# A change to a kernel

A Trainium2 kernel in raw Bass. Each change is traced through the code before it is run; then its result is given, and at the end why.

## The inputs

From the reference program:

~~~python
kernel_name = 'mk_vit_tower_cls_d1_tok_img1024_r4_6b4f64'
~~~

The reference program's inputs, by name, type and shape:

~~~text
x: float32 [16, 3, 96, 96]
cls_tok: float32 [1, 1, 256]
L0_tok_W: float32 [256, 768]
L0_tok_b: float32 [256]
L0_tok_cls_token: float32 [1, 1, 256]
L0_tok_pos_embedding: float32 [1, 37, 256]
L0_attn_wq: float32 [256, 256]
L0_attn_wk: float32 [256, 256]
L0_attn_wv: float32 [256, 256]
L0_attn_wo: float32 [256, 256]
L0_ffn_W1: float32 [1024, 256]
L0_ffn_b1: float32 [1024]
L0_ffn_W2: float32 [256, 1024]
L0_ffn_b2: float32 [256]
L0_ffn_scale: float32 []
~~~

## The kernel

This version passes the check below. Parts that the changes do not touch are left out, as marked.

~~~python
from contextlib import ExitStack
import numpy as np
import concourse.bass as bass
from concourse import mybir
F32 = mybir.dt.float32
F32R = mybir.dt.float32r
ALU = mybir.AluOpType
ACT = mybir.ActivationFunctionType
P = 128
B, CH, IMG, PATCH = 16, 3, 96, 16
NPATCH = (IMG // PATCH) ** 2
S = NPATCH + 2
D = 256
KD = CH * PATCH * PATCH
HID = 1024
EPS = 1e-5
KC, DC, HC = KD // P, D // P, HID // P
HALVES = 2
HB = B // HALVES
HT = HB * S
GROUP_IMAGES = (3, 3, 2)
GH = len(GROUP_IMAGES)
NG = HALVES * GH
GT = max(GROUP_IMAGES) * S
BLOCKS = (P, P, HT - 2 * P)
RANK = 4
PIECES = 3
PK = KC // PIECES
NROWS = 3 + 1 + NPATCH
LO_ROWS = 64
BANK = 512
WARM = 10
OFF_BLOCK = 1e30
C_ID = 0
C_ATT = C_ID + P
C_PM = C_ATT + 3
C_GM = C_PM + HB
C_IM = C_GM + HB
C_SE = C_IM + RANK
C_SP = C_SE + 1
C_IND = C_SP + 1
NCONST = C_IND + GT
# ... lines 43 to 61 left out
def images_of(g):
    return sum(GROUP_IMAGES[:g % GH]), GROUP_IMAGES[g % GH]
def span(g):
    b0, nb = images_of(g)
    return slice(b0 * S, (b0 + nb) * S), nb * S
def build(nc, x_t, w_t, rows, consts, wq, wk, wv_t, wo_t, w1_t, w2_t, b1_t, b2_t, scale, out_t):
    ctx = ExitStack()
    with ctx:
        def sb(name, shape, dt=F32):
            return ctx.enter_context(nc.sbuf_tensor(name, shape, dt))
        def sem(name):
            return ctx.enter_context(nc.semaphore(name))
        scratch = nc.dram_tensor("scratch", [B, D, S], F32, kind="Internal").ap()
# ... lines 75 to 101 left out
        xn = sb("xn", [GT, NG, D])
        stats = sb("stats", [GT, 4, GH, 6])
# ... lines 104 to 106 left out
        amat = sb("amat", [P, DC, D])
        xT = sb("xT", [P, HALVES, DC, HT])
# ... lines 109 to 113 left out
        rsum = sb("rsum", [GT, NG])
        rinv = sb("rinv", [GT, NG])
        pT = sb("pT", [GT, NG, GT])
        oT = sb("oT", [P, HALVES, DC, HT])
        o2T = sb("o2T", [P, HALVES, DC, HT])
        h2 = sb("h2", [GT, NG, D])
        h2T = xT
        x2T = w[:, :, :].rearrange("p k d -> p (k d)")[:, 0:HALVES * DC * HT].rearrange(
            "p (h c t) -> p h c t", h=HALVES, c=DC)
        x2_hi = sb("x2_hi", [P, HALVES, DC, HT], F32R)
# ... lines 124 to 132 left out
        even1 = sb("even1", [P, DC, P])
# ... lines 134 to 144 left out
        bank = [ctx.enter_context(nc.psum_tensor(f"bank{i}", [P, BANK], F32)) for i in range(8)]
        def tok_bank(g):
            return bank[g % GH]
        def xT_bank(half, c):
            return bank[((3, 4), (1, 2))[half][c]]
        def t_bank(half, c):
            return bank[((5, 6), (3, 4))[half][c]]
        def v_bank(g):
            return bank[(7, 0, 6, 5, 0, 7)[g]]
        def score_bank(g):
            return bank[(3, 4, 5, 1, 2, 6)[g]]
        pT_bank = score_bank
        def oT_bank(g):
            return bank[(7, 0, 6, 3, 4, 5)[g]]
        def o2T_bank(half, c):
            return bank[((3, 4), (2, 6))[half][c]]
        def y_bank(g):
            return bank[(5, 0, 7, 2, 6, 0)[g]]
        def hid_bank(k):
            return bank[(1, 3, 4, 5)[k % 4]]
        end_bank = (bank[2], bank[6])
        even_bank, odd_bank = bank[0], bank[7]
        ld_w = [sem(f"ld_tok_w{i}") for i in range(PIECES)]
        ld_x = [sem(f"ld_x{i}") for i in range(HALVES * PIECES)]
# ... lines 169 to 172 left out
        st_o = [sem(f"st_o{i}") for i in range(HALVES)]
# ... lines 174 to 178 left out
        pe_tok, pe_amat, pe_xT, pe_T, pe_v, pe_s, pe_pT, pe_oT, pe_o2T, pe_y = (
            sem(n) for n in ("pe_tok", "pe_amat", "pe_xT", "pe_T", "pe_v", "pe_s", "pe_pT", "pe_oT", "pe_o2T", "pe_y"))
        pe_x2T, pe_h2T, pe_p, pe_ev, pe_e4, pe_f1, pe_g, pe_out, pe_f2 = (
            sem(n) for n in ("pe_x2T", "pe_h2T", "pe_p", "pe_ev", "pe_e4", "pe_f1", "pe_g", "pe_out", "pe_f2"))
        h_ready, var_ready, rstd_ready, xn_ready, amat_ready, xT_ready, tT_ready, v_ready = (
            sem(n) for n in ("h_ready", "var_ready", "rstd_ready", "xn_ready", "amat_ready", "xT_ready",
                             "tT_ready", "v_ready"))
        sc_ready, exp_ready, pr_ready, pT_ready, oT_ready, o2T_ready, h2_ready = (
            sem(n) for n in ("sc_ready", "exp_ready", "pr_ready", "pT_ready", "oT_ready", "o2T_ready", "h2_ready"))
        x2T_first, x2T_second, x2hi_first, x2hi_second, x2lo_ready, h2T_ready, phi_ready, pm_ready, ev_ready, odd1_ready, even1_ready, even2_ready, odd2_ready, e4_ready, gelu_ready, gs_ready, gm_ready, out_ready = (
            sem(n) for n in ("x2T_first", "x2T_second", "x2hi_first", "x2hi_second", "x2lo_ready", "h2T_ready", "phi_ready", "pm_ready", "ev_ready",
                             "odd1_ready", "even1_ready", "even2_ready", "odd2_ready", "e4_ready",
                             "gelu_ready", "gs_ready", "gm_ready", "out_ready"))
        init_done, dve_chain, warm_ready = sem("init_done"), sem("dve_chain"), sem("warm_ready")
        def factors(half, first, c):
            return x2T[:, half, c, :].rearrange("p (b s) -> p s b", s=S)[:, first:first + 2 * RANK - 1:2, :]
        def inner(t):
            return t.unsqueeze(2).to_broadcast([P, RANK, 4, HB])
        def outer(t):
            return t.unsqueeze(1).to_broadcast([P, RANK, RANK, HB])
        def four(t):
            return t.rearrange("p (i r b) -> p i r b", i=RANK, b=HB)
        block = ctx.enter_context(nc.Block())
        @block.sync
        def _(sync):
# ... lines 204 to 215 left out
            for i in range(PIECES):
                k = slice(PK * i, PK * (i + 1))
                sync.dma_start(xr[:, 1, k, :], x_t[1, :, k, :]).then_inc(ld_x[PIECES + i], 16)
            sync.dma_start(wv_sb[:, :, :], wv_t).then_inc(ld_wv, 16)
            sync.dma_start(w1[:, :, :], w1_t).then_inc(ld_w1, 16)
            sync.dma_start(wo_sb[:, :, :], wo_t).then_inc(ld_wo, 16)
            sync.dma_start(w2[:, :, :], w2_t).then_inc(ld_w2, 16)
            sync.dma_start(b1_sb[:, :], b1_t).then_inc(ld_vec, 16)
            sync.dma_start(b2_sb[:, :], b2_t).then_inc(ld_vec, 16)
            sync.dma_start(scale_sb[:, :], scale.to_broadcast([P, 1])).then_inc(ld_vec, 16)
            for half in range(HALVES):
                for n, (b0, b1) in enumerate(((0, sum(GROUP_IMAGES[:2])), (sum(GROUP_IMAGES[:2]), HB))):
                    sync.wait_ge(oT_ready, GH * half + n + 2)
                    for c in range(DC):
                        sync.dma_start(scratch[HB * half + b0:HB * half + b1, P * c:P * (c + 1), :]
                                       .rearrange("b e q -> e b q"),
                                       oT[:, half, c, b0 * S:b1 * S].rearrange("p (b q) -> p b q", q=S))\
                            .then_inc(st_o[half], 16)
                sync.wait_ge(st_o[half], 16 * 2 * DC)
                back = scratch[HB * half:HB * (half + 1), :, :].rearrange("b e q -> (b e q)")
                sync.dma_start(o2[half][:, 0:2, :], back[0:2 * P * D].rearrange("(o r d) -> r o d", o=2, d=D))\
                    .then_inc(ld_o[half], 16)
                sync.dma_start(o2[half][0:BLOCKS[2], 2, :], back[2 * P * D:HT * D].rearrange("(r d) -> r d", d=D))\
                    .then_inc(ld_o[half], 16)
            for half in range(HALVES):
                for c in range(DC):
                    sync.wait_ge(out_ready, half * DC + c + 1)
                    sync.dma_start(out_t[c, :, half * HT:(half + 1) * HT], outT[:, half, c, :]).then_inc(st_out, 16)
            sync.wait_ge(st_out, 16 * HALVES * DC)
        @block.gpsimd
        def _(pool):
# ... lines 247 to 269 left out
        def _(act):
            act.wait_ge(init_done, 1)
            nc.scalar.activation(warm[0:1, 0:1], expo[0:1, 0:1], ACT.Exp)
            def x_high(i):
                act.wait_ge(ld_x[i], 16)
                half, k = i // PIECES, slice(PK * (i % PIECES), PK * (i % PIECES + 1))
                nc.scalar.copy(x_hi[:, half, k, :], xr[:, half, k, :]).then_inc(xhi_done, 1)
            def w_high(i):
                for landed in (ld_w0 if i == 0 else ld_w[i:i + 1]):
                    act.wait_ge(landed, 16)
                k = slice(PK * i, PK * (i + 1))
                nc.scalar.copy(w_hi[:, k, :], w[:, k, :]).then_inc(whi_done, 1)
            def h_rows(g):
                n = span(g)[1]
                act.wait_ge(pe_tok, g + 1)
                nc.scalar.copy(h[0:n, g, :], tok_bank(g)[0:n, 0:D]).then_inc(h_ready, 1)
            def move_xT(half):
                act.wait_ge(pe_xT, DC * half + 1)
                nc.scalar.copy(xT[:, half, 0, :], xT_bank(half, 0)[:, 0:HT]).then_inc(xT_ready, 1)
            def move_v(g):
                n = span(g)[1]
                act.wait_ge(pe_v, g + 1)
                nc.scalar.copy(v[0:n, g, :], v_bank(g)[0:n, 0:D]).then_inc(v_ready, 1)
            def exps(g):
                n = span(g)[1]
                act.wait_ge(sc_ready, g + 1)
                nc.scalar.activation(pr[0:n, g, 0:n], sc[0:n, g, 0:n], ACT.Exp, bias=negmax[0:n, g:g + 1],
                                     scale=-1.0, accum_out=rsum[0:n, g:g + 1]).then_inc(exp_ready, 1)
            def move_oT(g):
                n = span(g)[1]
                act.wait_ge(pe_oT, g + 1)
                nc.scalar.copy(oT[:, g // GH, :, span(g)[0]], oT_bank(g)[:, 0:DC * n].rearrange("p (c t) -> p c t", c=DC))\
                    .then_inc(oT_ready, 1)
            def move_o2T(half, c):
                act.wait_ge(pe_o2T, DC * half + c + 1)
                nc.scalar.copy(o2T[:, half, c, :], o2T_bank(half, c)[:, 0:HT]).then_inc(o2T_ready, 1)
            def move_x2T(half):
                act.wait_ge(pe_x2T, DC * half + 1)
                nc.scalar.copy(x2_hi[:, half, 0, :], end_bank[0][:, 0:HT]).then_inc(x2hi_first, 1)
                nc.scalar.copy(x2T[:, half, 0, :], end_bank[0][:, 0:HT]).then_inc(x2T_first, 1)
            def first_factors(half):
                act.wait_ge(x2T_first, half + 1)
                act.wait_ge(x2T_second, half + 1)
                if half:
                    act.wait_ge(pe_p, half)
                    act.wait_ge(pe_ev, half)
                for c in range(DC):
                    nc.scalar.copy(four(odd1[:, c, :]), inner(factors(half, 2, c))).then_inc(odd1_ready, 1)
                for c in range(DC):
                    nc.scalar.copy(four(even1[:, c, :]), inner(factors(half, 1, c))).then_inc(even1_ready, 1)
            def move_h2T(half):
                for c in range(DC):
                    act.wait_ge(pe_h2T, DC * half + c + 1)
                    nc.scalar.copy(h2T[:, half, c, :], end_bank[c][:, 0:HT]).then_inc(h2T_ready, 1)
            def p_high(half):
                act.wait_ge(pe_p, half + 1)
                if half:
                    act.wait_ge(pm_ready, half)
                nc.scalar.copy(p_hi[:, :], odd_bank[:, 0:HT]).then_inc(phi_ready, 1)
            def gelus(half, ks):
                for k in ks:
                    act.wait_ge(pe_f1, HC * half + k + 1)
                    if half:
                        act.wait_ge(pe_g, 1)
                    nc.scalar.activation(gr[:, k, :], hid_bank(k)[:, 0:HT], ACT.Gelu,
                                         bias=b1_sb[:, k:k + 1]).then_inc(gelu_ready, 1)
            def w1_high(c):
                act.wait_ge(ld_w1, 16)
                nc.scalar.copy(w1_hi[:, c, :], w1[:, c, :]).then_inc(w1hi_done, 1)
            def w2_high(c):
                act.wait_ge(ld_w2, 16)
                k = slice(4 * c, 4 * c + 4)
                nc.scalar.copy(w2_hi[:, k, :], w2[:, k, :]).then_inc(w2hi_done, 1)
            for i in range(1, PIECES):
                w_high(i)
                x_high(i)
            w_high(0)
            for g in range(GH):
                x_high(PIECES + g)
                h_rows(g)
            move_xT(0)
            h_rows(3)
            w1_high(0)
            w1_high(1)
            w2_high(0)
            move_v(0)
            for g in range(GH):
                exps(g)
            move_v(1)
            move_v(2)
            w2_high(1)
            h_rows(4)
            h_rows(5)
            for g in range(GH):
                move_oT(g)
            move_xT(1)
            move_v(3)
            for g in range(GH, NG):
                exps(g)
            move_v(4)
            move_o2T(0, 0)
            move_v(5)
            nc.scalar.activation(warm[0:1, 1:2], expo[0:1, 0:1], ACT.Gelu)
            for g in range(GH, NG):
                move_oT(g)
# ... lines 375 to 377 left out
            move_o2T(1, 0)
            act.wait_ge(ld_vec, 48)
            gelus(0, range(6))
            move_h2T(0)
            gelus(0, range(6, 7))
            move_x2T(1)
            gelus(0, range(7, HC))
            first_factors(1)
            move_h2T(1)
            p_high(1)
            gelus(1, range(HC))
        @block.vector
        def _(dve):
            chained = [0]
            def then(instruction):
                chained[0] += 1
                instruction.then_inc(dve_chain, 1)
                dve.wait_ge(dve_chain, chained[0])
            def w_low(i):
                k = slice(PK * i, PK * (i + 1))
                for landed in (ld_w0 if i == 0 else ld_w[i:i + 1]):
                    dve.wait_ge(landed, 16)
                dve.wait_ge(whi_done, i if i else PIECES)
                nc.vector.tensor_tensor(w_lo[:, k, :], w[:, k, :], w_hi[:, k, :], ALU.subtract).then_inc(wlo_done, 1)
            def x_low(i):
                half, k = i // PIECES, slice(PK * (i % PIECES), PK * (i % PIECES + 1))
                dve.wait_ge(ld_x[i], 16)
                dve.wait_ge(xhi_done, i)
                nc.vector.tensor_tensor(x_lo[:, half, k, :], xr[:, half, k, :], x_hi[:, half, k, :],
                                        ALU.subtract).then_inc(xlo_done, 1)
            def norm_stats(n, rows_, ready, g):
                t, i = span(g)[1], g % GH
                dve.wait_ge(ready, g + 1)
                then(nc.vector.bn_stats(stats[0:t, n, i, :], rows_[0:t, g, :]))
                then(nc.vector.bn_aggr(mv[0:t, n, i, :], stats[0:t, n, i, :]))
                nc.vector.tensor_scalar(ve[0:t, n, i:i + 1], mv[0:t, n, i, 1:2], EPS, None, ALU.add)\
                    .then_inc(var_ready, 1)
            def norm_rows(n, rows_, g):
                t, i = span(g)[1], g % GH
                dve.wait_ge(rstd_ready, GH * n + i + 1)
                if n >= HALVES:
                    dve.wait_ge(pe_xT, DC * (n - 1))
                nc.vector.tensor_scalar(xn[0:t, g, :], rows_[0:t, g, :], mv[0:t, n, i, 0:1], rstd[0:t, n, i:i + 1],
                                        ALU.subtract, ALU.mult).then_inc(xn_ready, 1)
            def move_xT(half):
                dve.wait_ge(pe_xT, DC * half + DC)
                nc.vector.tensor_copy(xT[:, half, 1, :], xT_bank(half, 1)[:, 0:HT]).then_inc(xT_ready, 1)
            def move_o2T(half, c):
                dve.wait_ge(pe_o2T, DC * half + c + 1)
                nc.vector.tensor_copy(o2T[:, half, c, :], o2T_bank(half, c)[:, 0:HT]).then_inc(o2T_ready, 1)
            def move_T(half):
                for c in range(DC):
                    dve.wait_ge(pe_T, DC * half + c + 1)
                    nc.vector.tensor_copy(tT[:, half, c, :], t_bank(half, c)[:, 0:HT]).then_inc(tT_ready, 1)
            def masked_max(g):
                nb = images_of(g)[1]
                n = nb * S
                dve.wait_ge(pe_s, g + 1)
                nc.vector.tensor_tensor_reduce(
                    out=sc[0:n, g, 0:n].rearrange("p (b k) -> p b k", k=S),
                    in0=score_bank(g)[0:n, 0:n].rearrange("p (b k) -> p b k", k=S),
                    in1=con[0:n, C_ATT:C_ATT + nb].unsqueeze(2).to_broadcast([n, nb, S]),
                    scale=1.0, scalar=3e38, op0=ALU.add, op1=ALU.min,
                    accum_out=negmax[0:n, g:g + 1]).then_inc(sc_ready, 1)
            def softmax_end(g):
                n = span(g)[1]
                dve.wait_ge(exp_ready, g + 1)
                then(nc.vector.reciprocal(rinv[0:n, g:g + 1], rsum[0:n, g:g + 1]))
                nc.vector.tensor_scalar(pr[0:n, g, 0:n], pr[0:n, g, 0:n], rinv[0:n, g:g + 1], None,
                                        ALU.mult).then_inc(pr_ready, 1)
            def move_pT(g):
                n = span(g)[1]
                dve.wait_ge(pe_pT, g + 1)
                nc.vector.tensor_copy(pT[0:n, g, 0:n], pT_bank(g)[0:n, 0:n]).then_inc(pT_ready, 1)
            def residual(g):
                n = span(g)[1]
                dve.wait_ge(pe_y, g + 1)
                nc.vector.tensor_tensor(h2[0:n, g, :], y_bank(g)[0:n, 0:D], h[0:n, g, :], ALU.add)\
                    .then_inc(h2_ready, 1)
            def second_T(half):
                dve.wait_ge(pe_x2T, DC * half + DC)
                nc.vector.tensor_copy(x2_hi[:, half, 1, :], end_bank[1][:, 0:HT]).then_inc(x2hi_second, 1)
                nc.vector.tensor_copy(x2T[:, half, 1, :], end_bank[1][:, 0:HT]).then_inc(x2T_second, 1)
            def x2_low(half):
                for c in range(DC):
                    dve.wait_ge((x2T_first, x2T_second)[c], half + 1)
                    nc.vector.tensor_tensor(x2_lo[:, half, c, :], x2T[:, half, c, :], x2_hi[:, half, c, :],
                                            ALU.subtract).then_inc(x2lo_ready, 1)
            def factors_ready(half):
                dve.wait_ge(pe_ev, half + 1)
                then(nc.vector.tensor_scalar(ev_raw[:, :], even_bank[:, 0:D], scale_sb[:, 0:1], None, ALU.mult))
                then(nc.vector.tensor_copy(ev_hi[:, :], ev_raw[:, :]))
                nc.vector.scalar_tensor_tensor(out=ev[:, half, :], in0=ev_raw[:, :],
                                               scalar=con[:, C_SE:C_SE + 1], in1=ev_hi[:, :],
                                               op0=ALU.mult, op1=ALU.subtract).then_inc(ev_ready, 1)
# ... lines 473 to 481 left out
            def projection_parts(half):
                dve.wait_ge(phi_ready, half + 1)
                then(nc.vector.scalar_tensor_tensor(out=p_part[:, :], in0=odd_bank[:, 0:HT],
                                                    scalar=con[:, C_SP:C_SP + 1], in1=p_hi[:, :],
                                                    op0=ALU.mult, op1=ALU.subtract))
                nc.vector.tensor_tensor(
                    pm[:, half, :].rearrange("p (b s) -> p b s", s=S),
                    p_part[:, :].rearrange("p (b s) -> p b s", s=S),
                    con[:, C_PM:C_PM + HB].unsqueeze(2).to_broadcast([P, HB, S]), ALU.mult).then_inc(pm_ready, 1)
            def split_g(half, ks):
                for k in ks:
                    dve.wait_ge(gelu_ready, HC * half + k + 1)
                    if half:
                        dve.wait_ge(pe_out, 1)
                    then(nc.vector.tensor_copy(g_hi[:, k, :], gr[:, k, :]))
                    nc.vector.tensor_tensor(g_lo[:, k, :], gr[:, k, :], g_hi[:, k, :], ALU.subtract)\
                        .then_inc(gs_ready, 1)
# ... lines 499 to 512 left out
            def w1_low(c):
                dve.wait_ge(w1hi_done, c + 1)
                nc.vector.tensor_tensor(w1_lo[:, c, :], w1[:, c, :], w1_hi[:, c, :], ALU.subtract).then_inc(w1lo_done, 1)
            def w2_low(c):
                k = slice(4 * c, 4 * c + 4)
                dve.wait_ge(w2hi_done, c + 1)
                nc.vector.tensor_tensor(w2_lo[:, k, :], w2[:, k, :], w2_hi[:, k, :], ALU.subtract).then_inc(w2lo_done, 1)
# ... lines 520 to 534 left out
            norm_stats(0, h, h_ready, 1)
            norm_rows(0, h, 0)
            norm_stats(0, h, h_ready, 2)
            x_low(PIECES + 2)
            norm_rows(0, h, 1)
            norm_rows(0, h, 2)
            dve.wait_ge(pe_amat, 1)
            nc.vector.tensor_scalar(amat[:, :, :].rearrange("p c d -> p (c d)"), bank[5][:, :], -0.25, None,
                                    ALU.mult).then_inc(amat_ready, 1)
            move_xT(0)
            norm_stats(1, h, h_ready, 3)
            w1_low(0)
            move_T(0)
            norm_rows(1, h, 3)
            for g in range(GH):
                masked_max(g)
            w1_low(1)
            for g in range(GH):
                softmax_end(g)
            norm_stats(1, h, h_ready, 4)
            for g in range(GH):
                move_pT(g)
            norm_rows(1, h, 4)
            w2_low(0)
            norm_stats(1, h, h_ready, 5)
            norm_rows(1, h, 5)
            move_xT(1)
            move_T(1)
            w2_low(1)
            for g in range(GH, NG):
                masked_max(g)
            for g in range(GH, NG):
                softmax_end(g)
            move_o2T(0, 1)
            for g in range(GH):
                residual(g)
                norm_stats(2, h2, h2_ready, g)
                if g:
                    norm_rows(2, h2, g - 1)
            norm_rows(2, h2, 2)
            for g in range(GH, NG):
                move_pT(g)
            second_T(0)
            x2_low(0)
            dve.wait_ge(ld_vec, 48)
            factors_ready(0)
            projection_parts(0)
            move_o2T(1, 1)
            split_g(0, range(2))
            for g in range(GH, NG):
                residual(g)
                norm_stats(3, h2, h2_ready, g)
            for g in range(GH, NG):
                norm_rows(3, h2, g)
            split_g(0, range(2, 6))
            second_T(1)
            split_g(0, range(6, 7))
            x2_low(1)
# ... lines 593 to 604 left out
        def _(pe):
# ... lines 606 to 620 left out
            def tok_group(g, pieces=range(PIECES)):
                pe.wait_ge(h_ready, g - GH + 1)
                pe.wait_ge(wlo_done, PIECES)
                for i in pieces:
                    pe.wait_ge(xlo_done, PIECES + i)
                    tok_piece(g, i)
                if PIECES - 1 in pieces:
                    tok_rows(g)
            def to_T(rows_, half, c, out, done, ready=None, before=0):
                for g in range(half * GH, (half + 1) * GH):
                    cols, n = span(g)
                    if ready is not None:
                        pe.wait_ge(ready, before + g + 1)
                    last = nc.tensor.transpose(out[:, cols], rows_[0:n, g, P * c:P * (c + 1)], ident[0:n, 0:n])
                last.then_inc(done, 1)
            def x_T(half):
                if half:
                    pe.wait_ge(h_ready, NG)
                for c in range(DC):
                    to_T(xn, half, c, xT_bank(half, c), pe_xT, xn_ready)
            def t_T(half):
                pe.wait_ge(amat_ready, 1)
                pe.wait_ge(xT_ready, DC * (half + 1))
                if half:
                    pe.wait_ge(pT_ready, 2)
                for c in range(DC):
                    for k in range(DC):
                        last = nc.tensor.matmul(t_bank(half, c)[:, 0:HT], amat[:, k, P * c:P * (c + 1)],
                                                xT[:, half, k, :], start=k == 0, stop=k == DC - 1)
                    last.then_inc(pe_T, 1)
            def values(g):
                half, (cols, n) = g // GH, span(g)
                pe.wait_ge(ld_wv, 16)
                if g:
                    pe.wait_ge(*((h_ready, 4), (tT_ready, DC), (pT_ready, GH), (oT_ready, 2), (oT_ready, 1))[g - 1])
                for k in range(DC):
                    last = nc.tensor.matmul(v_bank(g)[0:n, 0:D], xT[:, half, k, cols], wv_sb[:, k, :],
                                            start=k == 0, stop=k == DC - 1)
                last.then_inc(pe_v, 1)
            def scores(g):
                half, (cols, n) = g // GH, span(g)
                pe.wait_ge(tT_ready, DC * (half + 1))
                if half:
                    pe.wait_ge(oT_ready, GH)
                for k in range(DC):
                    last = nc.tensor.matmul(score_bank(g)[0:n, 0:n], tT[:, half, k, cols], xT[:, half, k, cols],
                                            start=k == 0, stop=k == DC - 1)
                last.then_inc(pe_s, 1)
            def attend_T(g):
                n = span(g)[1]
                pe.wait_ge(pr_ready, g + 1)
                nc.tensor.transpose(pT_bank(g)[0:n, 0:n], pr[0:n, g, 0:n], ident[0:n, 0:n]).then_inc(pe_pT, 1)
            def attend(g):
                n = span(g)[1]
                pe.wait_ge(pT_ready, g + 1)
                pe.wait_ge(v_ready, g + 1)
                pe.wait_ge(*((v_ready, 1), (v_ready, 2), (v_ready, 3), (o2T_ready, 1), (o2T_ready, DC), (h2_ready, 1))[g])
                for c in range(DC):
                    last = nc.tensor.matmul(oT_bank(g)[:, c * n:(c + 1) * n], v[0:n, g, P * c:P * (c + 1)],
                                            pT[0:n, g, 0:n], start=True, stop=True)
                last.then_inc(pe_oT, 1)
            def o2_T(half):
                pe.wait_ge(*((tT_ready, DC * HALVES), (x2T_first, 1))[half])
                if half:
                    pe.wait_ge(x2T_second, 1)
                pe.wait_ge(ld_o[half], 32)
                for c in range(DC):
                    for i, n in enumerate(BLOCKS):
                        last = nc.tensor.transpose(o2T_bank(half, c)[:, P * i:P * i + n],
                                                   o2[half][0:n, i, P * c:P * (c + 1)], ident[0:n, 0:n])
                    last.then_inc(pe_o2T, 1)
            def project(g):
                half, (cols, n) = g // GH, span(g)
                pe.wait_ge(ld_wo, 16)
                pe.wait_ge(o2T_ready, DC * (half + 1))
                pe.wait_ge(*((v_ready, 4), (v_ready, 5), (v_ready, 6), (o2T_ready, DC * HALVES),
                             (o2T_ready, DC * HALVES), (ev_ready, 1))[g])
                for k in range(DC):
                    last = nc.tensor.matmul(y_bank(g)[0:n, 0:D], o2T[:, half, k, cols], wo_sb[:, k, :],
                                            start=k == 0, stop=k == DC - 1)
                last.then_inc(pe_y, 1)
            def x2_T(half):
                pe.wait_ge(*((pT_ready, NG), (h2T_ready, DC))[half])
                for c in range(DC):
                    to_T(xn, half, c, end_bank[c], pe_x2T, xn_ready, NG)
            def h2_T(half):
                if half == 0:
                    pe.wait_ge(h2_ready, 5)
                else:
                    pe.wait_ge(x2T_first, 2)
                    pe.wait_ge(x2T_second, 2)
                for c in range(DC):
                    to_T(h2, half, c, end_bank[c], pe_h2T)
            def first_even_rows(half):
                pe.wait_ge(even1_ready, DC * (half + 1))
                pe.wait_ge(h2_ready, (2, NG)[half])
                for c in range(DC):
                    last = nc.tensor.transpose(even_bank[:, P * c:P * (c + 1)], even1[:, c, :], ident)
                last.then_inc(pe_ev, 1)
            def projection(half):
                pe.wait_ge(x2T_second, half + 1)
                pe.wait_ge(odd1_ready, DC * (half + 1))
                pe.wait_ge(*((h2_ready, GH), (pm_ready, 1))[half])
                for c in range(DC):
                    last = nc.tensor.matmul(odd_bank[:, 0:HT], odd1[:, c, :], x2T[:, half, c, :],
                                            start=c == 0, stop=c == DC - 1)
                last.then_inc(pe_p, 1)
            def second_even_rows(half):
                pe.wait_ge(even2_ready, DC * (half + 1))
                pe.wait_ge(ev_ready, HALVES)
                for c in range(DC):
                    last = nc.tensor.transpose(even_bank[:, P * c:P * (c + 1)], even2[:, half, c, :], ident)
                last.then_inc(pe_e4, 1)
            def hidden_high(half, k):
                pe.wait_ge(w1lo_done, DC)
                pe.wait_ge(x2hi_first, half + 1)
                if k >= 4:
                    pe.wait_ge(gelu_ready, HC * half + k - 3)
                elif half:
                    pe.wait_ge(gelu_ready, HC - 3 + k)
                else:
                    pe.wait_ge(*((pT_ready, 4), (oT_ready, 4), (oT_ready, 5), (oT_ready, NG))[k])
                cols = slice(P * k, P * (k + 1))
                for c in range(DC):
                    if c:
                        pe.wait_ge(x2hi_second, half + 1)
                    for part in (w1_lo, w1_hi):
                        nc.tensor.matmul(hid_bank(k)[:, 0:HT], part[:, c, cols], x2_hi[:, half, c, :],
                                         start=c == 0 and part is w1_lo, stop=False)
            def hidden_low(half, k):
                for c in range(DC):
                    pe.wait_ge(x2lo_ready, DC * half + c + 1)
                    nc.tensor.matmul(hid_bank(k)[:, 0:HT], w1_hi[:, c, P * k:P * (k + 1)], x2_lo[:, half, c, :],
                                     start=False, stop=False)
            def hidden_low_rank(half, k):
                i, c = k // 2, k % 2
                pe.wait_ge(pm_ready, half + 1)
                pe.wait_ge(ev_ready, half + 1)
                nc.tensor.matmul(hid_bank(k)[:, 0:HT], ev[32 * i:32 * (i + 1), half, P * c:P * (c + 1)],
                                 pm[32 * i:32 * (i + 1), half, :], start=False, stop=True).then_inc(pe_f1, 1)
            def output(half, k, cs):
                pe.wait_ge(*((h2T_ready, DC * HALVES), (out_ready, DC))[half])
                pe.wait_ge(w2lo_done, k // 4 + 1)
                pe.wait_ge(gs_ready, HC * half + k + 1)
                for c in cs:
                    cols = slice(P * c, P * (c + 1))
                    last = three(end_bank[c][:, 0:HT], w2_hi[:, k, cols], w2_lo[:, k, cols], g_hi[:, k, :],
                                 g_lo[:, k, :], k == 0, False)
                return last
# ... lines 770 to 784 left out
            def hidden(half, k):
                hidden_high(half, k)
                hidden_low(half, k)
                hidden_low_rank(half, k)
# ... lines 789 to 806 left out
            for c in range(DC):
                for k in range(DC):
                    last = nc.tensor.matmul(bank[5][:, D * c:D * (c + 1)], wq_sb[:, k, P * c:P * (c + 1)],
                                            wk_sb[:, k, :], start=k == 0, stop=k == DC - 1)
            last.then_inc(pe_amat, 1)
            tok_group(3, range(2))
            x_T(0)
            tok_group(3, range(2, PIECES))
            t_T(0)
            values(0)
            for g in range(GH):
                scores(g)
            values(1)
            values(2)
            tok_group(4)
            for g in range(GH):
                attend_T(g)
            tok_group(5)
            for g in range(GH):
                attend(g)
            x_T(1)
            t_T(1)
            values(3)
            for g in range(GH, NG):
                scores(g)
            values(4)
            o2_T(0)
            values(5)
            for g in range(GH):
                project(g)
            for g in range(GH, NG):
                attend_T(g)
            for g in range(GH, NG):
                attend(g)
            x2_T(0)
            for k in range(4):
                hidden_high(0, k)
            projection(0)
            first_even_rows(0)
            for k in range(4):
                hidden_low(0, k)
            o2_T(1)
            for k in range(4):
                hidden_low_rank(0, k)
            hidden(0, 4)
            for g in range(GH, NG):
                project(g)
            hidden(0, 5)
            h2_T(0)
            hidden(0, 6)
            x2_T(1)
            hidden(0, 7)
            h2_T(1)
            projection(1)
            first_even_rows(1)
            for k in range(HC):
                last = output(0, k, range(DC))
            last.then_inc(pe_out, 1)
            second_even_rows(0)
            hidden_on_odd(0)
# ... lines 867 to 878 left out
def kernel(x, cls_tok, L0_tok_W, L0_tok_b, L0_tok_cls_token, L0_tok_pos_embedding, L0_attn_wq, L0_attn_wk,
# ... lines 880 to 902 left out
    args = [nc.dram_tensor(k, a.shape, mybir.dt.from_np(a.dtype), kind="ExternalInput").ap() for k, a in arrays.items()]
    out_t = nc.dram_tensor("out_t", (DC, P, B * S), F32, kind="ExternalOutput").ap()
# ... lines 905 to 908 left out
~~~

## The check

Each version is built for the chip and then run in the instruction-level simulator with its race detector on. The run must end, and the outputs must be finite and agree with the reference within bounds. A version can fail by a data race, a semaphore race, a deadlock, NaN or inf, wrong values, a read of memory that it has not written, or a refusal by the build. The simulator fills memory that was never written with NaN and refuses most reads of bytes that still belong to an earlier tile. The race detector takes semaphore waits and drains, with what follows from them, as order. Queue order serves between TensorE's matmuls and transposes, except in the row-tile case below; on another engine it does not order a compute instruction's write after an earlier compute instruction's read, whatever the distance. It also counts as data races, when nothing orders them, two engines on one PSUM bank and 32-partition quadrant, reads included; two matmuls from different row tiles of one tiling mode into one bank and quadrant; and two Pool instructions in which different Q7 cores both read or both write the same 16 partitions, the cores being counted from each operand's start partition. A wait on an engine's compute instruction covers its earlier compute instructions. Most reads of SBUF or PSUM bytes last written under another tensor's name are refused, padding included.

## Change 1, to the kernel above

~~~diff
--- before.py
+++ after.py
@@ -114,7 +114,7 @@
         rsum = sb("rsum", [GT, NG])
         rinv = sb("rinv", [GT, NG])
         pT = sb("pT", [GT, NG, GT])
-        oT = sb("oT", [P, HALVES, DC, HT])
+        oT = sb("oT", [P, HALVES, HB, DC, S])
         o2T = sb("o2T", [P, HALVES, DC, HT])
         h2 = sb("h2", [GT, NG, D])
         h2T = xT
@@ -162,6 +162,8 @@
             return bank[(5, 0, 7, 2, 6, 0)[g]]
         def hid_bank(k):
             return bank[(1, 3, 4, 5)[k % 4]]
+        def x2T_bank(half, c):
+            return bank[((2, 6), (0, 7))[half][c]]
         end_bank = (bank[2], bank[6])
         even_bank, odd_bank = bank[0], bank[7]
         ld_w = [sem(f"ld_tok_w{i}") for i in range(PIECES)]
@@ -180,8 +182,8 @@
             sem(n) for n in ("pe_tok", "pe_amat", "pe_xT", "pe_T", "pe_v", "pe_s", "pe_pT", "pe_oT", "pe_o2T", "pe_y"))
         pe_x2T, pe_h2T, pe_p, pe_ev, pe_e4, pe_f1, pe_g, pe_out, pe_f2 = (
             sem(n) for n in ("pe_x2T", "pe_h2T", "pe_p", "pe_ev", "pe_e4", "pe_f1", "pe_g", "pe_out", "pe_f2"))
-        h_ready, var_ready, rstd_ready, xn_ready, amat_ready, xT_ready, tT_ready, v_ready = (
-            sem(n) for n in ("h_ready", "var_ready", "rstd_ready", "xn_ready", "amat_ready", "xT_ready",
+        h_ready, var_ready, rstd_ready, xn_ready, amat_ready, xT_first, xT_second, tT_ready, v_ready = (
+            sem(n) for n in ("h_ready", "var_ready", "rstd_ready", "xn_ready", "amat_ready", "xT_first", "xT_second",
                              "tT_ready", "v_ready"))
         sc_ready, exp_ready, pr_ready, pT_ready, oT_ready, o2T_ready, h2_ready = (
             sem(n) for n in ("sc_ready", "exp_ready", "pr_ready", "pT_ready", "oT_ready", "o2T_ready", "h2_ready"))
@@ -226,12 +228,10 @@
             for half in range(HALVES):
                 for n, (b0, b1) in enumerate(((0, sum(GROUP_IMAGES[:2])), (sum(GROUP_IMAGES[:2]), HB))):
                     sync.wait_ge(oT_ready, GH * half + n + 2)
-                    for c in range(DC):
-                        sync.dma_start(scratch[HB * half + b0:HB * half + b1, P * c:P * (c + 1), :]
-                                       .rearrange("b e q -> e b q"),
-                                       oT[:, half, c, b0 * S:b1 * S].rearrange("p (b q) -> p b q", q=S))\
-                            .then_inc(st_o[half], 16)
-                sync.wait_ge(st_o[half], 16 * 2 * DC)
+                    sync.dma_start(scratch[HB * half + b0:HB * half + b1, :, :]
+                                   .rearrange("b (c p) q -> p (b c) q", c=DC),
+                                   oT[:, half, b0:b1, :, :].rearrange("p b c q -> p (b c) q")).then_inc(st_o[half], 16)
+                sync.wait_ge(st_o[half], 16 * 2)
                 back = scratch[HB * half:HB * (half + 1), :, :].rearrange("b e q -> (b e q)")
                 sync.dma_start(o2[half][:, 0:2, :], back[0:2 * P * D].rearrange("(o r d) -> r o d", o=2, d=D))\
                     .then_inc(ld_o[half], 16)
@@ -285,7 +285,7 @@
                 nc.scalar.copy(h[0:n, g, :], tok_bank(g)[0:n, 0:D]).then_inc(h_ready, 1)
             def move_xT(half):
                 act.wait_ge(pe_xT, DC * half + 1)
-                nc.scalar.copy(xT[:, half, 0, :], xT_bank(half, 0)[:, 0:HT]).then_inc(xT_ready, 1)
+                nc.scalar.copy(xT[:, half, 0, :], xT_bank(half, 0)[:, 0:HT]).then_inc(xT_first, 1)
             def move_v(g):
                 n = span(g)[1]
                 act.wait_ge(pe_v, g + 1)
@@ -296,17 +296,18 @@
                 nc.scalar.activation(pr[0:n, g, 0:n], sc[0:n, g, 0:n], ACT.Exp, bias=negmax[0:n, g:g + 1],
                                      scale=-1.0, accum_out=rsum[0:n, g:g + 1]).then_inc(exp_ready, 1)
             def move_oT(g):
-                n = span(g)[1]
+                b0, nb = images_of(g)
                 act.wait_ge(pe_oT, g + 1)
-                nc.scalar.copy(oT[:, g // GH, :, span(g)[0]], oT_bank(g)[:, 0:DC * n].rearrange("p (c t) -> p c t", c=DC))\
+                nc.scalar.copy(oT[:, g // GH, b0:b0 + nb, :, :], oT_bank(g)[:, 0:DC * nb * S]
+                               .rearrange("p (c b q) -> p b c q", c=DC, b=nb))\
                     .then_inc(oT_ready, 1)
             def move_o2T(half, c):
                 act.wait_ge(pe_o2T, DC * half + c + 1)
                 nc.scalar.copy(o2T[:, half, c, :], o2T_bank(half, c)[:, 0:HT]).then_inc(o2T_ready, 1)
             def move_x2T(half):
                 act.wait_ge(pe_x2T, DC * half + 1)
-                nc.scalar.copy(x2_hi[:, half, 0, :], end_bank[0][:, 0:HT]).then_inc(x2hi_first, 1)
-                nc.scalar.copy(x2T[:, half, 0, :], end_bank[0][:, 0:HT]).then_inc(x2T_first, 1)
+                nc.scalar.copy(x2_hi[:, half, 0, :], x2T_bank(half, 0)[:, 0:HT]).then_inc(x2hi_first, 1)
+                nc.scalar.copy(x2T[:, half, 0, :], x2T_bank(half, 0)[:, 0:HT]).then_inc(x2T_first, 1)
             def first_factors(half):
                 act.wait_ge(x2T_first, half + 1)
                 act.wait_ge(x2T_second, half + 1)
@@ -314,9 +315,9 @@
                     act.wait_ge(pe_p, half)
                     act.wait_ge(pe_ev, half)
                 for c in range(DC):
+                    nc.scalar.copy(four(even1[:, c, :]), inner(factors(half, 1, c))).then_inc(even1_ready, 1)
+                for c in range(DC):
                     nc.scalar.copy(four(odd1[:, c, :]), inner(factors(half, 2, c))).then_inc(odd1_ready, 1)
-                for c in range(DC):
-                    nc.scalar.copy(four(even1[:, c, :]), inner(factors(half, 1, c))).then_inc(even1_ready, 1)
             def move_h2T(half):
                 for c in range(DC):
                     act.wait_ge(pe_h2T, DC * half + c + 1)
@@ -347,6 +348,8 @@
             for g in range(GH):
                 x_high(PIECES + g)
                 h_rows(g)
+            act.wait_ge(pe_amat, 1)
+            nc.scalar.mul(amat[:, :, :].rearrange("p c d -> p (c d)"), bank[5][:, :], -0.25).then_inc(amat_ready, 1)
             move_xT(0)
             h_rows(3)
             w1_high(0)
@@ -355,20 +358,21 @@
             move_v(0)
             for g in range(GH):
                 exps(g)
-            move_v(1)
-            move_v(2)
             w2_high(1)
             h_rows(4)
             h_rows(5)
-            for g in range(GH):
-                move_oT(g)
+            move_v(1)
+            move_oT(0)
+            move_v(2)
+            move_oT(1)
             move_xT(1)
+            move_oT(2)
             move_v(3)
             for g in range(GH, NG):
                 exps(g)
             move_v(4)
+            move_v(5)
             move_o2T(0, 0)
-            move_v(5)
             nc.scalar.activation(warm[0:1, 1:2], expo[0:1, 0:1], ACT.Gelu)
             for g in range(GH, NG):
                 move_oT(g)
@@ -380,10 +384,10 @@
             gelus(0, range(6))
             move_h2T(0)
             gelus(0, range(6, 7))
+            move_h2T(1)
+            gelus(0, range(7, HC))
             move_x2T(1)
-            gelus(0, range(7, HC))
             first_factors(1)
-            move_h2T(1)
             p_high(1)
             gelus(1, range(HC))
         @block.vector
@@ -405,13 +409,20 @@
                 dve.wait_ge(xhi_done, i)
                 nc.vector.tensor_tensor(x_lo[:, half, k, :], xr[:, half, k, :], x_hi[:, half, k, :],
                                         ALU.subtract).then_inc(xlo_done, 1)
-            def norm_stats(n, rows_, ready, g):
+            def norm_begin(n, rows_, ready, g):
                 t, i = span(g)[1], g % GH
                 dve.wait_ge(ready, g + 1)
-                then(nc.vector.bn_stats(stats[0:t, n, i, :], rows_[0:t, g, :]))
+                nc.vector.bn_stats(stats[0:t, n, i, :], rows_[0:t, g, :]).then_inc(dve_chain, 1)
+                chained[0] += 1
+                return chained[0]
+            def norm_end(n, g, stats_written):
+                t, i = span(g)[1], g % GH
+                dve.wait_ge(dve_chain, stats_written)
                 then(nc.vector.bn_aggr(mv[0:t, n, i, :], stats[0:t, n, i, :]))
                 nc.vector.tensor_scalar(ve[0:t, n, i:i + 1], mv[0:t, n, i, 1:2], EPS, None, ALU.add)\
                     .then_inc(var_ready, 1)
+            def norm_stats(n, rows_, ready, g):
+                norm_end(n, g, norm_begin(n, rows_, ready, g))
             def norm_rows(n, rows_, g):
                 t, i = span(g)[1], g % GH
                 dve.wait_ge(rstd_ready, GH * n + i + 1)
@@ -421,7 +432,7 @@
                                         ALU.subtract, ALU.mult).then_inc(xn_ready, 1)
             def move_xT(half):
                 dve.wait_ge(pe_xT, DC * half + DC)
-                nc.vector.tensor_copy(xT[:, half, 1, :], xT_bank(half, 1)[:, 0:HT]).then_inc(xT_ready, 1)
+                nc.vector.tensor_copy(xT[:, half, 1, :], xT_bank(half, 1)[:, 0:HT]).then_inc(xT_second, 1)
             def move_o2T(half, c):
                 dve.wait_ge(pe_o2T, DC * half + c + 1)
                 nc.vector.tensor_copy(o2T[:, half, c, :], o2T_bank(half, c)[:, 0:HT]).then_inc(o2T_ready, 1)
@@ -454,10 +465,21 @@
                 dve.wait_ge(pe_y, g + 1)
                 nc.vector.tensor_tensor(h2[0:n, g, :], y_bank(g)[0:n, 0:D], h[0:n, g, :], ALU.add)\
                     .then_inc(h2_ready, 1)
+            def second_norm(half):
+                begun = None
+                for g in range(GH * half, GH * (half + 1)):
+                    residual(g)
+                    if begun is not None:
+                        norm_end(2 + half, g - 1, begun)
+                    begun = norm_begin(2 + half, h2, h2_ready, g)
+                    if g > GH * half:
+                        norm_rows(2 + half, h2, g - 1)
+                norm_end(2 + half, g, begun)
+                norm_rows(2 + half, h2, g)
             def second_T(half):
                 dve.wait_ge(pe_x2T, DC * half + DC)
-                nc.vector.tensor_copy(x2_hi[:, half, 1, :], end_bank[1][:, 0:HT]).then_inc(x2hi_second, 1)
-                nc.vector.tensor_copy(x2T[:, half, 1, :], end_bank[1][:, 0:HT]).then_inc(x2T_second, 1)
+                nc.vector.tensor_copy(x2_hi[:, half, 1, :], x2T_bank(half, 1)[:, 0:HT]).then_inc(x2hi_second, 1)
+                nc.vector.tensor_copy(x2T[:, half, 1, :], x2T_bank(half, 1)[:, 0:HT]).then_inc(x2T_second, 1)
             def x2_low(half):
                 for c in range(DC):
                     dve.wait_ge((x2T_first, x2T_second)[c], half + 1)
@@ -535,29 +557,26 @@
             norm_stats(0, h, h_ready, 1)
             norm_rows(0, h, 0)
             norm_stats(0, h, h_ready, 2)
-            x_low(PIECES + 2)
             norm_rows(0, h, 1)
             norm_rows(0, h, 2)
-            dve.wait_ge(pe_amat, 1)
-            nc.vector.tensor_scalar(amat[:, :, :].rearrange("p c d -> p (c d)"), bank[5][:, :], -0.25, None,
-                                    ALU.mult).then_inc(amat_ready, 1)
+            x_low(PIECES + 2)
             move_xT(0)
             norm_stats(1, h, h_ready, 3)
-            w1_low(0)
             move_T(0)
             norm_rows(1, h, 3)
             for g in range(GH):
                 masked_max(g)
+            w1_low(0)
             w1_low(1)
             for g in range(GH):
                 softmax_end(g)
             norm_stats(1, h, h_ready, 4)
+            norm_rows(1, h, 4)
             for g in range(GH):
                 move_pT(g)
-            norm_rows(1, h, 4)
-            w2_low(0)
             norm_stats(1, h, h_ready, 5)
             norm_rows(1, h, 5)
+            w2_low(0)
             move_xT(1)
             move_T(1)
             w2_low(1)
@@ -565,28 +584,18 @@
                 masked_max(g)
             for g in range(GH, NG):
                 softmax_end(g)
-            move_o2T(0, 1)
-            for g in range(GH):
-                residual(g)
-                norm_stats(2, h2, h2_ready, g)
-                if g:
-                    norm_rows(2, h2, g - 1)
-            norm_rows(2, h2, 2)
             for g in range(GH, NG):
                 move_pT(g)
+            move_o2T(0, 1)
+            second_norm(0)
             second_T(0)
             x2_low(0)
             dve.wait_ge(ld_vec, 48)
             factors_ready(0)
             projection_parts(0)
             move_o2T(1, 1)
-            split_g(0, range(2))
-            for g in range(GH, NG):
-                residual(g)
-                norm_stats(3, h2, h2_ready, g)
-            for g in range(GH, NG):
-                norm_rows(3, h2, g)
-            split_g(0, range(2, 6))
+            second_norm(1)
+            split_g(0, range(6))
             second_T(1)
             split_g(0, range(6, 7))
             x2_low(1)
@@ -640,14 +649,15 @@
                     to_T(xn, half, c, xT_bank(half, c), pe_xT, xn_ready)
             def t_T(half):
                 pe.wait_ge(amat_ready, 1)
-                pe.wait_ge(xT_ready, DC * (half + 1))
                 if half:
                     pe.wait_ge(pT_ready, 2)
-                for c in range(DC):
-                    for k in range(DC):
+                for k in range(DC):
+                    pe.wait_ge((xT_first, xT_second)[k], half + 1)
+                    for c in range(DC):
                         last = nc.tensor.matmul(t_bank(half, c)[:, 0:HT], amat[:, k, P * c:P * (c + 1)],
                                                 xT[:, half, k, :], start=k == 0, stop=k == DC - 1)
-                    last.then_inc(pe_T, 1)
+                        if k == DC - 1:
+                            last.then_inc(pe_T, 1)
             def values(g):
                 half, (cols, n) = g // GH, span(g)
                 pe.wait_ge(ld_wv, 16)
@@ -700,20 +710,24 @@
                                             start=k == 0, stop=k == DC - 1)
                 last.then_inc(pe_y, 1)
             def x2_T(half):
-                pe.wait_ge(*((pT_ready, NG), (h2T_ready, DC))[half])
-                for c in range(DC):
-                    to_T(xn, half, c, end_bank[c], pe_x2T, xn_ready, NG)
+                if half:
+                    pe.wait_ge(ev_ready, 1)
+                    pe.wait_ge(pm_ready, 1)
+                else:
+                    pe.wait_ge(pT_ready, NG)
+                for c in range(DC):
+                    to_T(xn, half, c, x2T_bank(half, c), pe_x2T, xn_ready, NG)
             def h2_T(half):
-                if half == 0:
+                if half:
+                    pe.wait_ge(h2_ready, NG)
+                    pe.wait_ge(h2T_ready, DC)
+                else:
                     pe.wait_ge(h2_ready, 5)
-                else:
-                    pe.wait_ge(x2T_first, 2)
-                    pe.wait_ge(x2T_second, 2)
                 for c in range(DC):
                     to_T(h2, half, c, end_bank[c], pe_h2T)
             def first_even_rows(half):
                 pe.wait_ge(even1_ready, DC * (half + 1))
-                pe.wait_ge(h2_ready, (2, NG)[half])
+                pe.wait_ge(*((h2_ready, 2), (x2T_first, 2))[half])
                 for c in range(DC):
                     last = nc.tensor.transpose(even_bank[:, P * c:P * (c + 1)], even1[:, c, :], ident)
                 last.then_inc(pe_ev, 1)
@@ -816,50 +830,57 @@
             values(0)
             for g in range(GH):
                 scores(g)
-            values(1)
-            values(2)
             tok_group(4)
+            tok_group(5, range(2))
             for g in range(GH):
                 attend_T(g)
-            tok_group(5)
-            for g in range(GH):
-                attend(g)
+            tok_group(5, range(2, PIECES))
+            values(1)
+            attend(0)
+            values(2)
+            attend(1)
             x_T(1)
+            attend(2)
             t_T(1)
             values(3)
             for g in range(GH, NG):
                 scores(g)
             values(4)
+            values(5)
+            for g in range(GH, NG):
+                attend_T(g)
             o2_T(0)
-            values(5)
+            attend(3)
             for g in range(GH):
                 project(g)
-            for g in range(GH, NG):
-                attend_T(g)
-            for g in range(GH, NG):
-                attend(g)
+            attend(4)
+            attend(5)
             x2_T(0)
-            for k in range(4):
-                hidden_high(0, k)
+            hidden_high(0, 0)
+            hidden_high(0, 1)
+            first_even_rows(0)
             projection(0)
-            first_even_rows(0)
+            hidden_high(0, 2)
+            hidden_high(0, 3)
+            o2_T(1)
             for k in range(4):
                 hidden_low(0, k)
-            o2_T(1)
             for k in range(4):
                 hidden_low_rank(0, k)
-            hidden(0, 4)
             for g in range(GH, NG):
                 project(g)
+            hidden(0, 4)
             hidden(0, 5)
             h2_T(0)
             hidden(0, 6)
+            h2_T(1)
+            hidden(0, 7)
             x2_T(1)
-            hidden(0, 7)
-            h2_T(1)
+            for k in range(4):
+                output(0, k, range(DC))
+            first_even_rows(1)
             projection(1)
-            first_even_rows(1)
-            for k in range(HC):
+            for k in range(4, HC):
                 last = output(0, k, range(DC))
             last.then_inc(pe_out, 1)
             second_even_rows(0)
~~~

### Trace

1. Hunks in order.
- `oT` becomes `[P, HALVES, HB, DC, S]`. New `x2T_bank` is (2, 6) for half 0 and (0, 7) for half 1.
- `xT_ready` splits into `xT_first` and `xT_second`.
- Sync issues one scratch store per part; the `st_o` wait is 32.
- `move_xT` on ScalarE, `move_oT` and `move_x2T` follow the new names; `first_factors` writes `even1` before `odd1`.
- `amat` scaling moves to ScalarE (bank 5). ScalarE `move_v`, `move_oT`, `move_o2T`, `move_h2T`, `move_x2T` calls are reordered.
- VectorE gets `norm_begin`, `norm_end`, `second_norm`. `move_xT` and `second_T` are renamed inside; calls are reordered, and `move_pT` 3..5 goes ahead of `move_o2T(0, 1)`.
- TensorE `t_T` loops k outside c; waits change in `x2_T`, `h2_T`, `first_even_rows`.
- TensorE call order changes: `attend(3)` now directly follows `o2_T(0)`, before the `project` loop; `x2_T(1)` follows `h2_T(1)`; outputs 0..3 precede `first_even_rows(1)`.
Left out: chunks, tok_piece, tok_rows, three, the Pool body, some ScalarE and VectorE lines. None is guessed at.

2. `oT` layout. S = 38. The source of group 0 is bank 7, columns `c*114 + b*38 + q`, as `attend` writes at `c * n`. The rearrangement `"p (c b q) -> p b c q"` reads that order, and the destination is `oT[:, half, 0:3, :, :]`. The store merges `(b c)` in scratch: b steps 256*38 and c steps 128*38, so b is twice c, and they merge. In `oT`, b steps 76 and c steps 38, which also merges. Two stores per half raise `st_o[half]` to 32, matching `16 * 2`. The size is unchanged. Values stay right.

3. `amat` on ScalarE. `act.wait_ge(pe_amat, 1)` precedes the read of bank 5. `t_T(0)` waits `amat_ready` 1 before it writes bank 5. Is ScalarE blocked before that? TensorE issues the amat matmuls before `tok_group(3, range(2))`, so no cycle appears there.

4. `t_T`. k=0 waits `xT_first` half+1, k=1 waits `xT_second` half+1; each semaphore has one incrementing engine. The two c chains sit in separate banks (5, 6 or 3, 4), so each start clears only its own bank. `pe_T` rises at k=1 for c=0, then c=1, as `move_T` expects. For half 1, banks 3 and 4 were pT banks 0 and 1; `pT_ready` 2 frees them.

5. First-half bank reuse in the new TensorE order. `values(1)` (bank 0) waits `h_ready` 4, freeing tok 3. `attend(0)` (bank 7) waits `v_ready` 1. `values(2)` (bank 6) waits `tT_ready` 2. `attend(1)` (bank 0) waits `v_ready` 2. `x_T(1)` (banks 1, 2) waits `h_ready` 6. `attend(2)` (bank 6) waits `v_ready` 3. `scores(3..5)` (1, 2, 6) wait `tT_ready` 4 and `oT_ready` 3. `values(4)` (0) waits `oT_ready` 2, `values(5)` (7) waits `oT_ready` 1. ScalarE serves v1, oT0, v2, oT1, xT1, oT2, v3 in the same order as TensorE produces, so nothing waits in a circle.

6. `attend(3)`. It writes `oT_bank(3)` = bank 3. `o2T_bank(0, 0)` is bank 3 too, read by ScalarE in `move_o2T(0, 0)`: `nc.scalar.copy(o2T[:, half, c, :], o2T_bank(half, c)[:, 0:HT]).then_inc(o2T_ready, 1)`. The guard in `attend` for g=3 is `(o2T_ready, 1)`. Who can raise `o2T_ready` to 1? ScalarE's `move_o2T(0, 0)` after `pe_o2T` 1, and VectorE's `move_o2T(0, 1)` after `pe_o2T` 2. Both use the same semaphore.
Before the change, the three `project` calls came first, each with `pe.wait_ge(o2T_ready, DC * (half + 1))`, that is 2, so both copies were known complete. That cover is now behind `attend(3)`.

7. Does another wait of `attend(3)` order the ScalarE copy? `pT_ready` 4 comes from VectorE `move_pT(3)`, before the VectorE copy. `v_ready` 4 comes from ScalarE `move_v(3)`, which precedes `exps(3..5)`, `move_v(4)`, `move_v(5)` and `move_o2T(0, 0)`; it says nothing about the later copy. `o2_T(0)` waits `tT_ready` 4 and `ld_o[0]` 32, both earlier. Does VectorE's copy depend on ScalarE's? It waits only `pe_o2T` 2, and its preceding `move_pT` calls depend on `exps`, not on `move_v(5)` or `move_o2T(0, 0)`. So ScalarE may still be in `move_v(5)` while VectorE raises `o2T_ready` to 1. The wait is met by either increment, and in the bad order TensorE writes bank 3 while ScalarE has yet to read it. The fault holds: an ambiguous wait, with a bank 3 conflict as its consequence.

8. Remaining attends and projects. `project(0)` (bank 5) waits `v_ready` 4, `project(1)` (0) 5, `project(2)` (7) 6. `attend(4)` (bank 4) waits `o2T_ready` 2, both copies. `attend(5)` (bank 5) waits `h2_ready` 1, after `residual(0)`. These close on full or single-engine counts.

9. `second_norm`. Trip g=0: residual, `norm_begin`. Trip g=1: residual, `norm_end(2, 0, begun)` waits its `dve_chain` value, then `norm_begin` for 1, then `norm_rows` 0. No `then` runs between a begin and its end, so the counts agree. After the loop, g=2 ends and gets its rows. `stats` and `mv` have a slot per (n, i). `norm_rows` waits `pe_xT` 2 or 4, which protects the old `xn` rows.

10. Second-half banks. `x2_T(0)` (2, 6) waits `pT_ready` 6. `hidden_high(0, 1)` (bank 3) waits `oT_ready` 4; k=2, 3 wait 5 and 6. `first_even_rows(0)` (bank 0) waits `h2_ready` 2, `projection(0)` (bank 7) waits 3. `o2_T(1)` waits both `x2T` semaphores, each raised after the matching `x2_hi` copy. `project(5)` (bank 0) waits `ev_ready` 1. `h2_T(0)` waits `h2_ready` 5; `h2_T(1)` waits 6 and `h2T_ready` 2.

11. `x2_T(1)` (banks 0, 7). `ev_ready` 1 and `pm_ready` 1 free the even and odd readers, ScalarE's `p_hi` read included through `phi_ready`. `y_bank(5)` in bank 0 is freed by `h2_ready` 6 in `h2_T(1)`. `first_even_rows(1)` waits `x2T_first` 2, `projection(1)` waits `x2T_second` 2. Outputs 0..3 need `h2T_ready` 4 and `gs_ready` 4; ScalarE and VectorE reach both before their waits on `pe_x2T`, so no cycle shows in printed lines.

12. Weighing. The only fault found is in steps 6 and 7. The wait `o2T_ready` ≥ 1 can be met by increments of two unordered engines; that ambiguity is there on every schedule, while the overlapping access to bank 3 depends on timing. A semaphore race is therefore the expected first report, with a PSUM data race on bank 3 as the alternative.

Verdict before the run: it fails with a semaphore race (chance of passing: 6 in 100).

### Result

The version failed with a semaphore race.

~~~text
SemaphoreRace: DVE (I-454) increments semaphore 168:o2T_ready from 1 to 2 and is not ordered after PE (I-932)'s wait for it >= 1, which can be met by Activation (I-217) (incremented it to 1) and also by this update: on hardware the wait may pass after either.
~~~

## Trying a fix

Steps 6 and 7 found it: PE (I-932) is `attend(3)`'s wait on `o2T_ready` >= 1; Activation (I-217) is `move_o2T(0, 0)`, and DVE (I-454), raising 1 to 2, is `move_o2T(0, 1)`. Waiting for `DC` demands both increments; `attend(4)` already does.

~~~diff
--- before.py
+++ after.py
@@ -685,5 +685,5 @@
                 pe.wait_ge(pT_ready, g + 1)
                 pe.wait_ge(v_ready, g + 1)
-                pe.wait_ge(*((v_ready, 1), (v_ready, 2), (v_ready, 3), (o2T_ready, 1), (o2T_ready, DC), (h2_ready, 1))[g])
+                pe.wait_ge(*((v_ready, 1), (v_ready, 2), (v_ready, 3), (o2T_ready, DC), (o2T_ready, DC), (h2_ready, 1))[g])
                 for c in range(DC):
                     last = nc.tensor.matmul(oT_bank(g)[:, c * n:(c + 1) * n], v[0:n, g, P * c:P * (c + 1)],
~~~

Count 2 needs both copies, so bank 3 is read before `attend(3)` writes it. Half 1 increments follow `o2_T(1)`, later on TensorE. No circle forms: `move_o2T(0, 1)` follows `move_pT(3)` to `move_pT(5)`, whose transposes, like `o2_T(0)`, precede `attend(3)`. The printed bank waits and the `dve_chain` counts recount cleanly; the remaining risk is a later fault in the reordered second half, partly resting on left-out lines. Chance of passing: 89 in 100.

The patched version passed the check.

The run confirms the repair: with `DC` for group 3, both copies must be counted before `attend(3)` writes bank 3. That cures the fault; the patched version was not run on a chip. It gives up a possible overlap, since `attend(3)` now also waits for VectorE's copy out of bank 4, which it does not touch. Two semaphores, as with `xT_first` and `xT_second`, would keep it; that form was not run. The check reported no other fault in the patched version.

## Why change 1 failed

The rule behind the message: for a wait for at least a count, an uncounted increment is safe if it is ordered after the wait, or after the increments that the wait counted. VectorE's copy is ordered after neither.

The same wait stood in the kernel before the change. There the three `project` calls came first, each waiting for `DC * (half + 1)`, so both increments were already in.

A chip could be harmed. If VectorE finished first, TensorE could write the bank before or while ScalarE reads it. The Trainium skill's PSUM page says that a write and a read of one bank and quadrant at the same time raise an error and mostly give the reader wrong data. That order was not run.

The trace in hindsight. The verdict was right. Step 6 decided it, and step 7 ruled out cover from `pT_ready`, `v_ready` and the waits of `o2_T(0)`. The message settles that the ambiguous wait is reported first, with ScalarE's increment landing first in the run; the bank 3 overlap of step 12 did not appear. Step 11's freedom from a cycle rested on the printed lines; the failing run does not settle it, though the patched version, which keeps that order, passed.

To carry over. When a call moves ahead of others on its queue, list the waits that used to run before it; if its own wait counts only some of a semaphore's increments, check that each of the others is ordered after that wait or after the increments it counts, or that an earlier wait still covers them all.
